# A change to a kernel

A Trainium2 kernel in raw Bass. Each change is traced through the code before it is run; then its result is given, and at the end why.

## The inputs

From the reference program:

~~~python
kernel_name = 'mk_recurrent_d2_jaxref_r8_2ba5a2'
~~~

The reference program's inputs, by name, type and shape:

~~~text
L0_attn_x: float32 [2, 1024, 128]
L0_attn_Wq: float32 [128, 128]
L0_attn_bq: float32 [128]
L0_attn_Wk: float32 [128, 128]
L0_attn_bk: float32 [128]
L0_attn_Wv: float32 [128, 128]
L0_attn_bv: float32 [128]
L0_attn_Wp: float32 [128, 128]
L0_attn_bp: float32 [128]
L0_attn_bias_table: float32 [249, 16]
L0_attn_temperature: float32 [1]
L0_ffn_router_w: float32 [8, 128]
L0_ffn_expert_bias: float32 [8]
L0_ffn_w1: float32 [8, 256, 128]
L0_ffn_w3: float32 [8, 256, 128]
L0_ffn_w2: float32 [8, 128, 256]
L0_ffn_sw1: float32 [2, 256, 128]
L0_ffn_sw3: float32 [2, 256, 128]
L0_ffn_sw2: float32 [2, 128, 256]
L1_attn_W_Q: float32 [128, 128]
L1_attn_W_K: float32 [128, 128]
L1_attn_W_V: float32 [128, 128]
L1_attn_W_O: float32 [128, 128]
L1_ffn_ln1_w: float32 [128]
L1_ffn_ln1_b: float32 [128]
L1_ffn_ln2_w: float32 [128]
L1_ffn_ln2_b: float32 [128]
L1_ffn_smha_sim: float32 [128, 8]
L1_ffn_smha_gates: float32 [8]
L1_ffn_q_proj: float32 [8, 128, 128]
L1_ffn_k_proj: float32 [8, 128, 128]
L1_ffn_v_proj: float32 [8, 128, 128]
L1_ffn_o_proj: float32 [8, 128, 128]
L1_ffn_moe_sim: float32 [128, 8]
L1_ffn_moe_gates: float32 [8]
L1_ffn_w1: float32 [8, 128, 128]
L1_ffn_w2: float32 [8, 128, 128]
~~~

## The kernel

This version passes the check below. Parts that the changes do not touch are left out, as marked.

~~~python
import math
from contextlib import ExitStack
import concourse.bass as bass
from concourse import mybir
F32 = mybir.dt.float32
BF16 = mybir.dt.bfloat16
F32R = mybir.dt.float32r
ALU = mybir.AluOpType
ACT = mybir.ActivationFunctionType
AX = mybir.AxisListType
P = 128
C = 128
BATCH, SEQ = 2, 1024
TOK = BATCH * SEQ
NT = TOK // P
NC = TOK // 512
HEADS, HD = 16, 8
HG = 4
NG = HEADS // HG
GROUPS = BATCH * NG
KT = SEQ // P
PARTS = 3
PAIRS = HG // 2
HALVES = 2 * GROUPS
ROWS = 6 * HD
TROWS = ROWS + PARTS
Q_ROWS = ((0, 0, 3), (1, 3, 2), (2, 5, 1))
K_ROWS = ((0, 3), (3, 2), (5, 1))
RING = 4
# ... lines 30 to 32 left out
DREV = 384
# ... lines 34 to 52 left out
def s_units(layer, H):
    h = H % 2
    out = []
    for q in ((2, 3, 0, 1) if h == 0 else (4, 5, 6, 7)):
        width = SEQ if layer == 0 else (q + 1) * P
        for kh in range(2):
            w = min(512, width - 512 * kh)
            if w > 0:
                out += [("S", H, 2 * pr + hh, q, kh, w) for pr in range(PAIRS) for hh in range(2)]
# ... lines 62 to 67 left out
def s_stream(layer):
    stream, late, ends = [], [], []
    for H in range(HALVES):
        for n, what in enumerate(s_units(layer, H)):
# ... lines 72 to 75 left out
        ends.append(len(stream))
        late += [("K", H, COMBINE_AFTER), ("M", H, MAX_AFTER)]
    return stream + [(name, K) for name, K, k in late], ends
# ... lines 79 to 82 left out
def s_plan(layer):
    stream, ends = s_stream(layer)
    marks = [min(ends[H] + lead(layer, H), len(stream)) if H + 1 < HALVES else len(stream) for H in range(HALVES)]
    plan = []
    for H in range(HALVES):
        part = stream[marks[H]:marks[H + 1] if H + 1 < HALVES else len(stream)]
# ... lines 89 to 94 left out
                t_done += 512 - steps[i][1]
            here[i].append(what)
            done += cost(what)
        if layer == 1 and H == HALVES - 1:
            here[5].append(("C",))
        plan.append(here)
    return stream[:marks[0]], plan
def ring_of(layer):
    first, plan = s_plan(layer)
    place, n = {}, 0
    for what in first + [w for H in plan for step in H for w in step]:
        if what[0] != "K":
            place[what] = n
            n += 1
    return place, n
def block_net(nc, a, out):
    ctx = ExitStack()
    with ctx:
        def sb(name, shape, dt=F32):
            return ctx.enter_context(nc.sbuf_tensor(name, shape, dt))
        def sem(name):
            return ctx.enter_context(nc.semaphore(name))
        def dram(name, shape, dt):
            return nc.dram_tensor(name, shape, dt).ap()
# ... lines 119 to 125 stand in the diff
            return PS[:, n * 512 + lo:n * 512 + hi]
        xT = sb("xT", [P, TOK])
        xnT = sb("xnT", [P, TOK])
        n1T = sb("n1T", [P, TOK])
        ident = sb("ident", [P, P])
# ... lines 131 to 136 stand in the diff
        mask_qk = sb("mask_qk", [P, P], BF16)
        sum_col = sb("sum_col", [P, 32])
        prefer = sb("prefer", [P, EXP])
        wq = sb("wq", [P, 2, C])
        wk = sb("wk", [P, 2, C])
        wv = sb("wv", [P, 2, C])
        wo = sb("wo", [P, 2, NG, C])
        router = sb("router", [P, 3, 32])
        simsq = sb("simsq", [P, 2, EXP])
        cols = sb("cols", [P, 10])
        bvb = sb("bvb", [P, C])
        erow = sb("erow", [P, 3, EXP])
        small = sb("small", [P, 10, NT])
        gl = sb("gl", [P, 3, 160])
        combT = sb("combT", [P, P])
        mx = sb("mx", [P, 2, 2, 2 * 2 * 4])
        mneg = sb("mneg", [P, 2, 16])
        mrest = sb("mrest", [P, 2, 16])
        mparts = sb("mparts", [P, 2, 48], BF16)
        mrow = sb("mrow", [48, 2, P], BF16)
        sums = sb("sums", [P, 2, 16])
        rsums = sb("rsums", [P, 2, 16])
        with ExitStack() as over:
            def part(name, kib, dt=F32R):
# ... lines 161 to 163 left out
            part("below_x_lo", 8, F32)
            x_lo = part("x_lo", 8)
            part("below_e", 48, F32)
            e_hi_lo = part("e_hi_lo", 16)
            m_hi = part("m_hi", 8)
            w12_hi = part("w12_hi", 8)
            part("below_g", 4, F32)
            g_hi_lo = part("g_hi_lo", 16)
            w_hi_lo = part("w_hi_lo", 12)
            fw_lo = part("fw_lo", 24)
        arena = sb("arena", [P, 144 * 256])
        fw = sb("fw", [P, 6 * 1024])
        def at(kib, size):
            return arena[:, kib * 256:(kib + size) * 256]
        def bf(kib, size):
            return at(kib, size).bitcast(BF16)
        q_at = [4 * G for G in range(GROUPS)]
        k_at = [48, 52, 56, 60, 32, 36, 40, 44]
        Qs = [bf(k, 4).rearrange("p (r t) -> p r t", r=PAIRS) for k in q_at]
        Ks = [bf(k, 4).rearrange("p (r t) -> p r t", r=PAIRS) for k in k_at]
        ones_rows = bf(62, 2)[0:32 * PARTS, :]
        V = at(64, 8).rearrange("p (g k c) -> p g k c", g=GROUPS, k=KT)
        sT1 = at(64, 8)
        Vst = at(72, 8).rearrange("p (s k j c) -> p s k j c", s=2, k=KT, j=HG)
# ... lines 188 to 194 stand in the diff
        lrow = at(140, 2)
        q32, k32 = at(80, 8), at(88, 8)
        qsp = bf(100, 12).rearrange("p (a t) -> p a t", a=PARTS)
        ksp = bf(112, 12).rearrange("p (a t) -> p a t", a=PARTS)
        gate_tmp = at(129, 3)
        gate1_tmp = at(132, 3)
        RB = [fw[:, 0:1024].rearrange("p (s q) -> p s q", s=2), at(136, 4).rearrange("p (s q) -> p s q", s=2)]
        def gate_bufs(n):
            tmp = gate1_tmp if n == 1 else gate_tmp
            return [tmp[:, k * 128:(k + 1) * 128].rearrange("p (t e) -> p t e", e=EXP) for k in range(4)] + [
                tmp[:, 512:640].rearrange("p (e t) -> p e t", e=EXP)]
        stats = gate_tmp[:, 640:736].rearrange("p (t n) -> p t n", t=NT)
        tblr = at(124, 5)[0:HEADS, 0:REL]
        dfull = at(124, 5)[0:HEADS, 256:256 + DREV]
        dpart = at(124, 5)[0:HEADS, 640:1216].bitcast(BF16).rearrange("h (a n) -> h a n", a=PARTS)
        cwb = at(100, 16).rearrange("p (s t) -> p s t", s=2)
        fw0 = fw[:, 0:1536].rearrange("p (s n) -> p s n", s=2)
        fa = fw[:, 2048:3072].rearrange("p (s n) -> p s n", s=2)
        fg = fw[:, 3072:5120].rearrange("p (s n) -> p s n", s=4)
        x_r = [x_hi, x_lo]
        g_r = [g_hi_lo[:, 2048 * h:2048 * (h + 1)].rearrange("p (s n) -> p s n", s=4) for h in range(2)]
        w_r = w_hi_lo[:, :].rearrange("p (s h n) -> p s h n", s=2, h=2)
        fwo = fw[:, 3 * 1024:4 * 1024].rearrange("p (e c) -> p e c", e=EXP)
# ... lines 218 to 250 left out
        qk_stored = [[sem(f"qk_stored{l}{b}") for b in range(BATCH)] for l in range(2)]
        drev_ready, drev_stored = sem("drev_ready"), sem("drev_stored")
# ... lines 253 to 267 left out
        h_ld = [sem(f"h_ld{s}") for s in range(2)]
# ... lines 269 to 308 left out
        def _(sp):
# ... lines 310 to 312 left out
            first = [(dst[:, 0, :], a[name]) for dst, name in ((wq, "L0_attn_Wq"), (wk, "L0_attn_Wk"), (wv, "L0_attn_Wv"))]
            first += [(cols[:, k:k + 1], a[name].rearrange("(p a) -> p a", a=1)) for k, name in enumerate(("L0_attn_bq", "L0_attn_bk"))]
            first += [(temp, a["L0_attn_temperature"].partition_broadcast(P)), (bvb[:, :], a["L0_attn_bv"].partition_broadcast(P)),
                      (erow[:, 0, :], a["L0_ffn_expert_bias"].partition_broadcast(P))]
            assert len(first) == FIRST_LOADS
            for dst, src in first:
# ... lines 319 to 326 left out
            late += [(cols[:, k:k + 1], a[name].rearrange("(p a) -> p a", a=1)) for k, name in enumerate((
                "L0_attn_bp", "L1_ffn_ln1_w", "L1_ffn_ln1_b", "L1_ffn_ln2_w", "L1_ffn_ln2_b"), 2)]
            late += [(dst[:, 1, :], a[name]) for dst, name in ((wq, "L1_WQT"), (wk, "L1_WKT"), (wv, "L1_WVT"))]
            for l, name in enumerate(("L0_attn_Wp", "L1_WOT")):
                w_v = a[name].rearrange("(g j d) c -> j d g c", g=NG, j=HG)
                late += [(wo[32 * j:32 * j + HD, l, :, :], w_v[j]) for j in range(HG)]
            assert len(late) == LATE_LOADS
            for dst, src in late:
                sp.dma_start(dst, src).then_inc(late_in, 16)
            def store_qk(l, b):
                sp.wait_ge(split_done, 4 * l + 2 * b + 1)
                for part, row, times in Q_ROWS:
                    src = qsp[:, part, b * SEQ:(b + 1) * SEQ]
                    for n in range(times):
                        dst = bass.AP(tensor=q_dram[l].tensor, offset=(b * HEADS * ROWS + (row + n) * HD) * SEQ,
                                      ap=[[ROWS * SEQ, HEADS], [SEQ, HD], [1, SEQ]])
                        sp.dma_start(dst, src).then_inc(qk_stored[l][b], 16)
                sp.wait_ge(split_done, 4 * l + 2 * b + 2)
                for row, parts in K_ROWS:
                    for n in range(parts):
                        dst = bass.AP(tensor=k_dram[l].tensor, offset=(b * HEADS * TROWS + (row + n) * HD) * SEQ,
                                      ap=[[TROWS * SEQ, HEADS], [SEQ, HD], [1, SEQ]])
                        sp.dma_start(dst, ksp[:, n, b * SEQ:(b + 1) * SEQ]).then_inc(qk_stored[l][b], 16)
            def load_stacks(l, n):
                for hh in range(2):
                    for dr, rows, at_ in ((q_dram[l], ROWS, q_at), (k_dram[l], TROWS, k_at)):
                        src = bass.AP(tensor=dr.tensor, offset=(2 * n * HG + hh) * rows * SEQ,
                                      ap=[[SEQ, rows], [2 * rows * SEQ, 2 * PAIRS], [1, SEQ]])
                        dst = bf(at_[2 * n], 8)[64 * hh:64 * hh + rows, :].rearrange("p (r t) -> p r t", r=2 * PAIRS)
                        sp.dma_start(dst, src).then_inc(att[l][f"ld{n}"], 16)
# ... lines 357 to 365 stand in the diff
                if H:
                    sp.wait_ge(A["m_ld"], 64 * H)
                for j in range(HG):
                    row, first = 64 * (j % 2) + ROWS, 12 * (PAIRS * (j % 2) + j // 2)
                    dst = Qs[G][row:row + PARTS, j // 2, 512 * h:512 * (h + 1)].rearrange("p (q t) -> p q t", t=P)
                    sp.dma_start(dst, mrow[first:first + 12, H % 2, :]).then_inc(A["m_ld"], 16)
            def sums_out(l, H):
                sp.wait_ge(att[l]["o_ev"], H + 1)
                sp.dma_start(sums[:, H % 2, :], Osb[HD:P:32, H % 2, :].rearrange("j (c e) -> j c e", e=16))\
                    .then_inc(att[l]["sum_in"], 16)
            def sums_back(l, H):
                A = att[l]
                sp.wait_ge(A["sum_inv"], H + 1)
                sp.dma_start(sum_dram[l][H].rearrange("j (c e) -> (j c) e", e=16), rsums[:, H % 2, :]).then_inc(A["sum_out"], 16)
                sp.wait_ge(A["sum_out"], 16 * (H + 1))
                if H >= 1:
                    sp.wait_ge(A["r_done"], H)
                src = bass.AP(tensor=sum_dram[l].tensor, offset=H * HG * 512, ap=[[512, HG], [0, 32], [1, 512]])
                sp.dma_start(RB[l][:, H % 2, :], src).then_inc(A["rb_in"], 16)
            def attention_feed(l, between=None):
                A = att[l]
                max_rows(l, 0)
                for H in range(HALVES):
                    if H >= 1:
                        sums_out(l, H - 1)
                    if l == 0 and H % 2 == 1 and H // 2 + 2 < GROUPS:
                        sp.wait_ge(A["st_ps"], HG * steps_before(l, H))
                        load_bias(H // 2 + 2)
                    if l == 1 and H + 1 < HALVES:
                        max_rows(l, H + 1)
                    if H >= 1:
                        sums_back(l, H - 1)
                    if l == 0 and H + 1 < HALVES:
                        max_rows(l, H + 1)
                    if between and H == HALVES - 1:
                        between()
                sums_out(l, HALVES - 1)
                sums_back(l, HALVES - 1)
            sp.wait_ge(ones_set, 1)
            for l in range(2):
                dst = bass.AP(tensor=k_dram[l].tensor, offset=ROWS * SEQ, ap=[[TROWS * SEQ, GROUPS * HG], [SEQ, PARTS], [1, SEQ]])
                sp.dma_start(dst, ones_rows).then_inc(ones_stored, 16)
            for b in range(BATCH):
                store_qk(0, b)
# ... lines 410 to 417 stand in the diff
            for b in range(BATCH):
                sp.wait_ge(qk_stored[0][b], 16 * 12)
            sp.wait_ge(ones_stored, 16 * 2)
            comb_rows = comb_dram[0].rearrange("(e t) k -> e (t k)", e=EXP)
            def load_gate(e, slot):
                sp.dma_start(cwb[:, slot, :], comb_rows[e].partition_broadcast(P)).then_inc(f_c[slot], 16)
            load_gate(0, 1)
            def next_expert(n, slot, routed, first=False):
                sp.wait_ge(wlo_made, n + 1)
                sp.dma_start(fw0[:, slot, 0:768], a["ffn_w"][n + 2]).then_inc(f_w[slot], 16)
                if routed:
                    if not first:
                        sp.wait_ge(gw_made, n * 8)
                    load_gate(n + 1, slot)
            next_expert(0, 0, True, True)
            next_expert(1, 1, True)
            with sp.Fori(0, 2) as it:
                next_expert(it * 2 + 2, 0, True)
                next_expert(it * 2 + 3, 1, True)
            next_expert(6, 0, True)
# ... lines 438 to 444 stand in the diff
            load_bias(1)
            load_stacks(0, 3)
            attention_feed(0)
            sp.wait_ge(att[0]["r_done"], HALVES)
            sp.wait_ge(y_ev, NC)
            for n_, name in enumerate(("q_proj", "k_proj", "v_proj", "o_proj", "w1", "w2")):
                sp.dma_start(fw[:, n_ * 1024:(n_ + 1) * 1024].rearrange("p (e c) -> p e c", e=EXP),
                             a["L1_ffn_" + name].rearrange("e c h -> c e h")).then_inc(fw_in, 16)
            store_qk(1, 0)
            sp.wait_ge(qk_stored[1][0], 16 * 12)
            load_stacks(1, 0)
            load_stacks(1, 1)
            store_qk(1, 1)
            sp.wait_ge(z_ready, 12)
            sp.wait_ge(qk_stored[1][1], 16 * 12)
            load_stacks(1, 2)
            load_stacks(1, 3)
            rows = [comb_dram[n].rearrange("(e t) k -> e (t k)", e=EXP) for n in (1, 2)]
            def load_rw(n, *experts):
                for e in experts:
                    sp.dma_start(rwb[e], rows[n][e].partition_broadcast(P)).then_inc(rw_in[e], 16)
            def load_first_rw():
                sp.wait_ge(att[1]["ring_free"], place[1]["C",] + 1)
                sp.dma_start(comb_dram[1], combT[:, :]).then_inc(comb_stored, 16)
                sp.wait_ge(comb_stored, 32)
                sp.wait_ge(att[1]["st_ps"], HG * steps_before(1, 12))
                load_rw(0, 0, 1, 2, 3, 4, 5)
            attention_feed(1, load_first_rw)
            sp.wait_ge(att[1]["st_ps"], HG * steps_before(1, HALVES))
            load_rw(0, 6, 7)
            sp.wait_ge(cb_ev, 2)
            sp.dma_start(comb_dram[2], combT[:, :]).then_inc(comb_stored, 16)
            sp.wait_ge(comb_stored, 48)
            load_rw(1, *range(EXP))
            o_v = out.rearrange("b (t p) c -> p (b t) c", p=P)
            for c in range(NC):
                sp.wait_ge(fin_ev, c + 1)
                sp.dma_start(o_v[:, 4 * c:4 * c + 4, :], otok[:, 4 * c:4 * c + 4, :]).then_inc(stored, 16)
            sp.wait_ge(stored, 16 * NC)
        @block.gpsimd
        def _(pool):
            own = Chain(pool, pool_own)
            g = nc.gpsimd
            g.memset(wo[:, :, :, :], 0.0).then_inc(zero_done, 1)
            g.memset(router[:, :, :], 0.0).then_inc(zero_done, 1)
            for e in range(EXP):
# ... lines 491 to 497 stand in the diff
                    (ident, [[-1, P]], 0, 1, ALU.not_equal, 1.0),
                    (identb, [[-1, P]], 0, 1, ALU.not_equal, 1.0),
                    (flip, [[1, P]], -(P - 1), 1, ALU.not_equal, 1.0),
# ... lines 501 to 512 stand in the diff
            ins.then_inc(const_done, 1)
            def attention(l):
                A = att[l]
                pool.wait_ge(v_ev, 4 * (l + 1))
                def stage(G):
                    if G >= 2:
                        pool.wait_ge(A["av_done"], steps_before(l, 2 * (G - 1)))
                    src = V[:, G, :, :].rearrange("p k (j c) -> p k j c", j=HG)
                    g.tensor_copy(Vst[:, G % 2, :, :, 0:HD], src).then_inc(A["v_staged"], 1)
                def max_parts(H):
                    par = H % 2
                    if two_halves(l, H):
                        pool.wait_ge(A["mx_ready"], two_before(l, H))
                        src = mneg[:, par, :]
                    else:
                        pool.wait_ge(A["ring_free"], last_s(l, H))
                        src = mx[:, par, 0, :]
                    part = [mparts[:, par, :].rearrange("p (h a c) -> p h a c", h=HG, a=PARTS)[:, :, a, :] for a in range(PARTS)]
                    src = src.rearrange("p (h c) -> p h c", h=HG)
                    rest = mrest[:, par, :].rearrange("p (h c) -> p h c", h=HG)
                    own.link(g.tensor_copy(part[0], src))
                    own.link(g.tensor_tensor(rest, src, part[0], ALU.subtract))
                    own.link(g.tensor_copy(part[1], rest))
                    g.tensor_tensor(part[2], rest, part[1], ALU.subtract).then_inc(A["mp_ready"], 1)
                def normalise(H):
                    G, h = H // 2, H % 2
                    pool.wait_ge(A["rb_in"], 16 * (H + 1))
                    g.tensor_tensor(OT[:, G, 512 * h:512 * (h + 1)], Osb[:, h, :], RB[l][:, h, :], ALU.mult).then_inc(A["r_done"], 1)
                stage(0)
                max_parts(0)
                for H in range(HALVES):
                    if H % 2 == 0 and H // 2 + 1 < GROUPS:
# ... lines 545 to 555 left out
            for c in range(NC):
                part = slice(512 * c, 512 * (c + 1))
# ... lines 558 to 580 left out
            for c in range(NC):
                part = slice(512 * c, 512 * (c + 1))
# ... lines 583 to 585 left out
        def _(act):
            s = nc.scalar
            def copies(first, dst, count_from):
                for c in range(NC):
                    act.wait_ge(tr_ps, count_from + c + 1)
                    s.activation(dst(c), bank(first + c), ACT.Copy).then_inc(tr_ev, 1)
            def split_hi(l, b):
                part = slice(b * SEQ, (b + 1) * SEQ)
                for n, (src, dst) in enumerate(((q32, qsp), (k32, ksp))):
                    act.wait_ge(q_ev if n == 0 else k_ev, 4 * l + 2 * b + 2)
                    s.activation(dst[:, 0, part], src[:, part], ACT.Copy).then_inc(hi_done, 1)
                for n, (src, dst) in enumerate(((q32, qsp), (k32, ksp))):
# ... lines 598 to 606 left out
            def attention(l):
# ... lines 608 to 614 left out
                for H in range(HALVES):
                    for i, (kt, off) in enumerate(t_steps(l, H)):
# ... lines 617 to 619 left out
                        for j in range(HG):
# ... lines 621 to 640 left out
            for b in range(BATCH):
# ... lines 642 to 648 left out
            for c in range(NC):
                part = slice(512 * c, 512 * (c + 1))
# ... lines 651 to 654 left out
            def g_hi(base, u, gated):
                U = base + u
                if gated:
                    act.wait_ge(gw_made, U - 7)
                else:
                    act.wait_ge(g_made, U + 1)
                if not (isinstance(U, int) and U < 4):
                    act.wait_ge(y_done, U - 3)
# ... lines 663 to 680 left out
            for b in range(BATCH):
# ... lines 682 to 692 left out
            for b in range(BATCH):
# ... lines 694 to 706 left out
            for c in range(NC):
                act.wait_ge(att[1]["pj_ps"], c + 1)
                if c == 0:
                    act.wait_ge(att[1]["v_staged"], GROUPS)
                s.activation(sT1[:, 512 * c:512 * (c + 1)], bank(c), ACT.Copy).then_inc(att[1]["pj_ev"], 1)
            with act.Fori(0, BATCH) as b:
# ... lines 713 to 722 left out
                for qt in range(KT):
# ... lines 724 to 729 left out
                    if qt in (6, 7):
                        half = qt - 6
                        act.wait_ge(o1_ps, b * 2 + half + 1)
                        s.activation(attnT[:, bass.ds(b * SEQ + 512 * half, 512)], bank(6 + half), ACT.Copy).then_inc(o1_ev, 1)
# ... lines 734 to 745 left out
            for c in range(NC):
                part = slice(512 * c, 512 * (c + 1))
# ... lines 748 to 750 left out
            with act.Fori(0, BATCH) as b:
# ... lines 752 to 769 left out
        def _(dve):
# ... lines 771 to 792 left out
            def split_rest(l, b):
                part = slice(b * SEQ, (b + 1) * SEQ)
                for n, (src, dst) in enumerate(((q32, qsp), (k32, ksp))):
                    dve.wait_ge(hi_done, 4 * l + 2 * b + n + 1)
                    v.tensor_tensor(src[:, part], src[:, part], dst[:, 0, part], ALU.subtract).then_inc(rest_done, 1)
                for n, (src, dst) in enumerate(((q32, qsp), (k32, ksp))):
# ... lines 799 to 861 left out
            def attention(l):
                A = att[l]
                def sequence(units):
                    for what in units:
# ... lines 866 to 872 left out
                        U = place[l][what]
                        dve.wait_ge(A["ring_full"], U + 1)
                        if what[0] == "S":
                            _, H, j, q, kh, w = what
                            n = 8 * (j % 2) + 4 * (j // 2) + q % 4
                            v.reduce_max(mx[:, H % 2, kh, n:n + 1], bank(U % RING, 0, w), axis=AX.X, negate=True).then_inc(A["ring_free"], 1)
                        elif what[0] == "M":
# ... lines 880 to 882 left out
                            v.tensor_copy(mrow[:, H % 2, :], bank(U % RING, 0, P)[0:48, :]).then_inc(A["ring_free"], 1)
                        else:
                            v.tensor_copy(combT[:, :], bank(U % RING, 0, P)).then_inc(A["ring_free"], 1)
# ... lines 886 to 910 left out
            def values(l, first):
                for c in range(NC):
                    dve.wait_ge(v_ps, 4 * l + c + 1)
                    b, k0 = c // 2, 4 * (c % 2)
                    dst = V[:, b * NG:(b + 1) * NG, k0:k0 + 4, :].rearrange("p g k c -> p k g c")
                    src = bank(first + c).rearrange("p (k g c) -> p k g c", k=4, g=NG)
                    if l == 0:
                        bias = bvb[:, :].rearrange("p (g c) -> p g c", g=NG).unsqueeze(1).to_broadcast([P, 4, NG, 32])
# ... lines 919 to 921 left out
            for b in range(BATCH):
# ... lines 923 to 933 left out
            own.link(v.tensor_scalar(dfull[:, DREV - 1 - REL:DREV - 1], tblr[:, :], tblr[:, 0:1], qscale[0:HEADS, :],
                                     ALU.subtract, ALU.mult))
            own.link(v.tensor_copy(dpart[:, 0, :], dfull[:, :]))
            own.link(v.tensor_tensor(dfull[:, :], dfull[:, :], dpart[:, 0, :], ALU.subtract))
            own.link(v.tensor_copy(dpart[:, 1, :], dfull[:, :]))
            v.tensor_tensor(dpart[:, 2, :], dfull[:, :], dpart[:, 1, :], ALU.subtract).then_inc(drev_ready, 1)
            dve.wait_ge(lg_ps, 1)
            dve.wait_ge(const_done, 1)
            lg = gate_bufs(0)[0]
            own.link(v.tensor_copy(by_tile(lg[:, :, :].rearrange("p t e -> p (t e)")), logits_of(2)[:, :, :, 0:EXP]))
            own.link(v.tensor_tensor(lg[:, :, :], lg[:, :, :], per_expert(erow[:, 0, :]), ALU.add))
            gate(0)
            dve.wait_ge(gate_exp, 1)
            own.link(v.tensor_scalar(gl[:, 0, 0:2 * EXP], gl[:, 0, 0:2 * EXP], 1.0, None, ALU.add))
            own.link(v.reciprocal(erow[:, 1:3, :].rearrange("p a e -> p (a e)"), gl[:, 0, 0:2 * EXP]))
            v.tensor_tensor(simsq[:, :, :], router[:, 1:3, 0:EXP], router[:, 1:3, 0:EXP], ALU.mult).then_inc(gneg, 1)
            def g_lo(base, u):
                U = base + u
                dve.wait_ge(ghi_made, U + 1)
                v.tensor_tensor(g_r[1][:, u % 4, :], fg[:, u % 4, :], g_r[0][:, u % 4, :], ALU.subtract).then_inc(glo_made, 1)
            def ffn_units(n, n_term, base, slot, kind):
                start = n_term + base
                for u in range(8):
                    if u >= 2:
                        g_lo(start, u - 2)
                    elif not (isinstance(start, int) and start == 0):
                        g_lo(start - 8, u + 6)
                    dve.wait_ge(a_made, start + u + 1)
                    if not (isinstance(start, int) and start + u < 4):
                        dve.wait_ge(glo_made, start + u - 3)
                    v.tensor_tensor(fg[:, u % 4, :], bank(2 * (u % 2) + 1), fa[:, u % 2, :], ALU.mult).then_inc(g_made, 1)
                    if u == 4 and not (isinstance(n, int) and n == FFN_SEQ - 1):
                        weights_lo(n + 1, 1 - slot)
            dve.wait_ge(drev_stored, 16 * PARTS * BATCH)
            ffn_experts(dve, ffn_units)
            for u in (6, 7):
                g_lo(72, u)
            attention(0)
            for c in range(NC):
                dve.wait_ge(att[0]["pj_ps"], c + 1)
                part = slice(512 * c, 512 * (c + 1))
                dve.wait_ge(y_ev, c + 1)
                own.link(v.scalar_tensor_tensor(n1T[:, part], bank(c), bp, n1T[:, part], ALU.add, ALU.mult))
                v.tensor_tensor(xT[:, part], xT[:, part], n1T[:, part], ALU.add).then_inc(att[0]["pj_ev"], 1)
            layer_norm(2, xtok, ztok, lambda c: dve.wait_ge(tr_ev, 8 + c + 1))
            for b in range(BATCH):
                for c in (2 * b, 2 * b + 1):
                    dve.wait_ge(q_ps, 4 + c + 1)
                    v.tensor_scalar(q32[:, 512 * c:512 * (c + 1)], bank(c), 1.0 / math.sqrt(HD), None, ALU.mult).then_inc(q_ev, 1)
                split_rest(1, b)
            values(1, 0)
            dve.wait_ge(z_ready, 8)
            layer_norm(3, ztok, zz)
            gate_raw(1)
            attention(1)
            dve.wait_ge(att[1]["pj_ev"], NC)
            with dve.Fori(0, BATCH) as b:
                own.enter(b, 16)
                tok = bass.ds(b * SEQ, SEQ)
                for e in range(EXP + 1):
# ... lines 994 to 1034 left out
                for c in range(2):
                    sl = bass.ds(b * SEQ + 512 * c, 512)
# ... lines 1037 to 1042 left out
            with dve.Fori(0, BATCH) as b:
                for u in range(2 * EXP + 2):
# ... lines 1045 to 1048 left out
                    if u < 2 * EXP:
# ... lines 1050 to 1054 left out
                        v.tensor_tensor(gg[:, u % 4, :], ga[:, u % 4, :], rwb[e][:, bass.ds(b * SEQ + 512 * c, 512)], ALU.mult).then_inc(i_g, 1)
                dve.wait_ge(i_used, b * 16 + 16)
                for c in range(2):
                    sl = bass.ds(b * SEQ + 512 * c, 512)
                    v.tensor_tensor(hsT[:, sl], bank(4 + c), hsT[:, sl], ALU.add).then_inc(moe_ev, 1)
            for c in range(NC):
                part = slice(512 * c, 512 * (c + 1))
# ... lines 1062 to 1065 left out
        def _(pe):
            def mm(out_, lhsT, rhs, start=True, stop=True):
                return nc.tensor.matmul(out_, lhsT, rhs, start=start, stop=stop)
            def split_mm(out_, w, x, start=True, stop=True):
                mm(out_, w[0], x[0], start=start, stop=False)
                mm(out_, w[0], x[1], start=False, stop=False)
                return mm(out_, w[1], x[0], start=False, stop=stop)
            def transposes(src, first, ready):
                for c in range(NC):
                    ready(c)
                    for k in range(4):
                        ins = nc.tensor.transpose(bank(first + c, P * k, P * (k + 1)), src(4 * c + k), ident[:, :])
                    ins.then_inc(tr_ps, 1)
            def project_qk(l, q_first, k_first, ready):
                for b in range(BATCH):
                    for w, first, done in ((wq, q_first, q_ps), (wk, k_first, k_ps)):
                        for c in (2 * b, 2 * b + 1):
                            ready(c)
                            mm(bank(first + c), w[:, l, :], xnT[:, 512 * c:512 * (c + 1)]).then_inc(done, 1)
            def project_v(l, first, ready):
                for c in range(NC):
                    ready(c)
                    for k in range(4):
                        t = 4 * c + k
                        ins = mm(bank(first + c, P * k, P * (k + 1)), xnT[:, t * P:(t + 1) * P], wv[:, l, :])
                    ins.then_inc(v_ps, 1)
            def comb_T(n, b_):
                pe.wait_ge(comb_ready, n + 1)
                nc.tensor.transpose(bank(b_, 0, P), gate_bufs(n)[4][:, :, :].rearrange("p e t -> p (e t)"), ident[:, :]).then_inc(cb_ps, 1)
            def gate_rows(n, srcT, b_rows, b_out):
                if n:
                    pe.wait_ge(sq_ready, n)
                sq = zz.rearrange("p t c -> p (t c)")
                for c in range(NC):
                    part = slice(512 * c, 512 * (c + 1))
                    dst = PS[32 * c:32 * (c + 1), 512 * b_rows:512 * (b_rows + 1)]
                    ins = mm(dst, router[:, n, :], srcT[:, part], stop=not n)
                    if n:
                        ins = mm(dst, sum_col[:, :], sq[:, part], start=False)
                ins.then_inc(rows_ps, 1)
                if n:
                    pe.wait_ge(gneg, 1)
                    mm(bank(5, 0, EXP), ones[:, :], simsq[:, n - 1, :])
                pe.wait_ge(rows_ev, n + 1)
                for k in range(4):
                    ins = nc.tensor.transpose(bank(b_out, P * k, P * (k + 1)), lrow[:, P * k:P * (k + 1)], ident[:, :])
# ... lines 1112 to 1121 stand in the diff
                    dst = bank(U % RING, 0, w)
                    biased = l == 0 and q < 2 and kh == 1
                    masked = l == 1 and q // 4 == kh
                    ins = mm(dst, Qs[G][row:row + ROWS, pr, q * P:(q + 1) * P], Ks[G][row:row + ROWS, pr, 512 * kh:512 * kh + w],
                             stop=not (biased or masked))
# ... lines 1127 to 1137 stand in the diff
                        return
                    U = place[l][what]
                    if what[0] == "S":
                        _, H, j, q, kh, w = what
                        if what == s_units(l, H)[0] and H % 4 == 0:
                            pe.wait_ge(A[f"ld{H // 4}"], 64)
                        if l == 0 and H % 2 == 0 and q < 2:
                            pe.wait_ge(h_ld[H // 2 % 2], 64 * (H // 4 + 1))
                    elif what[0] == "M":
                        pe.wait_ge(A["mp_ready"], what[1] + 1)
                    else:
                        pe.wait_ge(comb_ready, 2)
                    if U >= RING:
                        pe.wait_ge(A["ring_free"], U - RING + 1)
                    if what[0] == "S":
                        s_unit(U, what)
                    elif what[0] == "M":
                        mm(bank(U % RING, 0, P)[0:48, :], mparts[:, what[1] % 2, :], identb[:, :]).then_inc(A["ring_full"], 1)
                    else:
                        nc.tensor.transpose(bank(U % RING, 0, P), gate_bufs(1)[4][:, :, :].rearrange("p e t -> p (e t)"),
                                            ident[:, :]).then_inc(A["ring_full"], 1)
                def st_step(H, i, j):
                    kt, off = t_steps(l, H)[i]
                    G, h, pr, row = H // 2, H % 2, j // 2, 64 * (j % 2)
                    m = HG * (steps_before(l, H) + i) + j
                    if m >= 3:
                        pe.wait_ge(A["e_done"], m - 2)
                    w = 512 - off
                    q0 = 512 * h + off
# ... lines 1167 to 1184 stand in the diff
                    kt, off = steps[i]
                    G = H // 2
                    n = steps_before(l, H) + i
                    pe.wait_ge(A["e_done"], HG * (n + 1))
                    if i == 0:
                        pe.wait_ge(A["v_staged"], G + 1)
                        if H:
                            pe.wait_ge(A["o_ev"], H)
                    for j in range(HG):
                        ins = mm(PS[32 * j:32 * (j + 1), 7 * 512 + off:8 * 512], Vst[:, G % 2, kt, j, :],
                                 Pr[:, (HG * n + j) % 8, 0:512 - off], start=i == 0, stop=i == len(steps) - 1)
                    ins.then_inc(A["av_done"], 1)
                for what in first_units[l]:
                    ring_unit(what)
                if l == 0:
                    pe.wait_ge(y_ev, NC)
                before = None
                for H in range(HALVES):
                    pe.wait_ge(A["m_ld"], 64 * (H + 1))
                    for i in range(len(t_steps(l, H))):
                        todo = unit_plan[l][H][i]
                        n = len(todo)
                        for j in range(HG):
                            st_step(H, i, j)
                            if j == 2 and before:
                                av_step(*before)
                            for what in todo[n * j // HG:n * (j + 1) // HG]:
# ... lines 1212 to 1215 left out
                for c in range(NC):
                    pe.wait_ge(A["r_done"], (8, 8, 15, 16)[c])
                    for g in range(NG):
                        ins = mm(bank(c), wo[:, l, g, :], OT[:, (c // 2) * NG + g, 512 * (c % 2):512 * (c % 2 + 1)],
                                 start=g == 0, stop=g == NG - 1)
# ... lines 1221 to 1238 left out
            def down(start, u, slot, first, last):
                pe.wait_ge(glo_made, start + u + 1)
                w0 = 512 + 128 * (u % 2)
                split_mm(bank(4 + u // 2), [w_r[:, slot, h, w0:w0 + 128] for h in range(2)],
                         [g_r[h][:, u % 4, :] for h in range(2)], start=first and u % 2 == 0,
                         stop=last and u % 2 == 1).then_inc(y_done, 1)
# ... lines 1245 to 1278 left out
            with pe.Fori(0, BATCH) as b:
# ... lines 1280 to 1287 left out
                for c in range(2):
                    for k in range(4):
                        ins = nc.tensor.transpose(bank(6 + c, P * k, P * (k + 1)), vT[:, (4 * c + k) * P:(4 * c + k + 1) * P], ident[:, :])
                    ins.then_inc(vt_ps, 1)
                pe.wait_ge(vt_ev, b * 4 + 4)
                def scores(qt):
# ... lines 1294 to 1297 left out
                    for k0 in range(0, w, 512):
                        k1 = min(w, k0 + 512)
                        ins = mm(PS[:, lo + k0:lo + k1], qT[:, qt * P:(qt + 1) * P], kT[:, k0:k1], stop=k1 != w)
                    ins = mm(PS[:, lo + w - P:lo + w], identb[:, :], mask_qk[:, :], start=False)
                    ins.then_inc(s1_ps, 1)
                def p_transposes(qt):
# ... lines 1304 to 1306 left out
                    for k in range(qt + 1):
                        ins = nc.tensor.transpose(PS[:, 2048 + k * P:2048 + (k + 1) * P], P1[qt % 2][:, k * P:(k + 1) * P], ident[:, :])
                    ins.then_inc(pt_ps, 1)
                def values(half):
                    pe.wait_ge(pt_ev, b * KT + 4 * half + 4)
                    for kt in range(4 * half + 4):
                        off = max(0, kt - 4 * half) * P
                        ins = mm(bank(6 + half, off, 512), vtok[:, kt, :], PT[:, kt, off:512], start=kt == 0, stop=kt == 4 * half + 3)
# ... lines 1315 to 1324 left out
                for e in range(EXP):
                    pe.wait_ge(ox_made, b * EXP + e + 1)
                    for c in range(2):
                        ins = mm(bank(c), fwo[:, e, :], Xe[e % 2][:, 512 * c:512 * (c + 1)], start=e == 0, stop=e == EXP - 1)
# ... lines 1329 to 1338 left out
            with pe.Fori(0, BATCH) as b:
                for u in range(2 * EXP + LAG):
                    if u < 2 * EXP:
# ... lines 1342 to 1344 left out
                        split_mm(bank(u % 4), [w_e_hi[4][:, e, :], w_e_lo[4][:, e, :]],
                                 [n2_r[h][:, bass.ds(b * SEQ + 512 * c, 512)] for h in range(2)]).then_inc(i_ps, 1)
# ... lines 1347 to 1352 left out
            for c in range(NC):
                pe.wait_ge(fin_x, c + 1)
                for k in range(4):
                    t = 4 * c + k
                    ins = nc.tensor.transpose(bank(c, P * k, P * (k + 1)), hsT[:, t * P:(t + 1) * P], ident[:, :])
# ... lines 1358 to 1362 left out
def kernel(**inputs):
# ... lines 1364 to 1384 left out
    out = nc.dram_tensor("out_x", (BATCH, SEQ, C), F32, kind="ExternalOutput").ap()
# ... lines 1386 to 1388 left out
~~~

## The check

Each version is built for the chip and then run in the instruction-level simulator with its race detector on. The run must end, and the outputs must be finite and agree with the reference within bounds. A version can fail by a data race, a semaphore race, a deadlock, NaN or inf, wrong values, a read of memory that it has not written, or a refusal by the build. The simulator fills memory that was never written with NaN and refuses most reads of bytes that still belong to an earlier tile.

## Change 1, to the kernel above

~~~diff
--- before.py
+++ after.py
@@ -119,7 +119,7 @@
         q_dram = [dram(f"q_dram{l}", (GROUPS * HG, ROWS, SEQ), BF16) for l in range(2)]
         k_dram = [dram(f"k_dram{l}", (GROUPS * HG, TROWS, SEQ), BF16) for l in range(2)]
         sum_dram = [dram(f"sum_dram{l}", (HALVES, HG, 512), F32) for l in range(2)]
-        drev_dram = dram("drev_dram", (GROUPS, HG, PARTS, DREV), BF16)
+        drev_dram = dram("drev_dram", (GROUPS, HG, 2, PARTS, DREV), BF16)
         comb_dram = [dram(f"comb_dram{n}", (P, P), F32) for n in range(3)]
         PS = ctx.enter_context(nc.psum_tensor("PS", [P, 8 * 512], F32))
         def bank(n, lo=0, hi=512):
@@ -131,6 +131,7 @@
         ones = sb("ones", [P, P])
         identb = sb("identb", [P, P], BF16)
         flip = sb("flip", [P, P], BF16)
+        flip_sw = sb("flip_sw", [P, P], BF16)
         identb_sw = sb("identb_sw", [P, P], BF16)
         mask_kq_sw = sb("mask_kq_sw", [P, P], BF16)
         mask_kq = sb("mask_kq", [P, P], BF16)
@@ -188,7 +189,7 @@
         Pr = at(80, 16).rearrange("p (s q) -> p s q", s=8)
         Osb = at(96, 4).rearrange("p (s q) -> p s q", s=2)
         OT = at(100, 32).rearrange("p (g q) -> p g q", g=GROUPS)
-        Hst = bf(132, 12).rearrange("p (s j a c) -> p s j a c", s=2, j=HG, a=PARTS)
+        Hst = bf(132, 12).rearrange("p (s r x c) -> p s r x c", s=2, r=PAIRS, x=2 * PARTS)
         xtok = at(32, 8).rearrange("p (t c) -> p t c", t=NT)
         ztok = at(40, 8).rearrange("p (t c) -> p t c", t=NT)
         zz = at(132, 8).rearrange("p (t c) -> p t c", t=NT)
@@ -357,9 +358,10 @@
             def load_bias(G):
                 parity = G % 2
                 for j in range(HG):
-                    src = bass.AP(tensor=drev_dram.tensor, offset=G * (HG * PARTS * DREV) + j * PARTS * DREV,
-                                  ap=[[1, P], [DREV, PARTS], [1, 256]])
-                    sp.dma_start(Hst[:, parity, j, :, :], src).then_inc(h_ld[parity], 16)
+                    row = 64 * (j % 2)
+                    src = bass.AP(tensor=drev_dram.tensor, offset=(G * HG + j) * 2 * PARTS * DREV,
+                                  ap=[[1, 64], [DREV, 2 * PARTS], [1, 256]])
+                    sp.dma_start(Hst[row:row + 64, parity, j // 2, :, :], src).then_inc(h_ld[parity], 16)
             def max_rows(l, H):
                 A, G, h = att[l], H // 2, H % 2
                 sp.wait_ge(A["ring_free"], place[l]["M", H] + 1)
@@ -410,8 +412,9 @@
             sp.wait_ge(drev_ready, 1)
             for part in range(PARTS):
                 for b in range(BATCH):
-                    dst = drev_dram[b * NG:(b + 1) * NG, :, part, :].rearrange("g j n -> (g j) n")
-                    sp.dma_start(dst, dpart[:, part, :]).then_inc(drev_stored, 16)
+                    for half in range(2):
+                        dst = drev_dram[b * NG:(b + 1) * NG, :, half, part, 0:DREV - 64 * half].rearrange("g j n -> (g j) n")
+                        sp.dma_start(dst, dpart[:, part, 64 * half:DREV]).then_inc(drev_stored, 16)
             sp.wait_ge(cb_ev, 1)
             sp.dma_start(comb_dram[0], combT[:, :]).then_inc(comb_stored, 16)
             sp.wait_ge(comb_stored, 16)
@@ -438,7 +441,7 @@
             next_expert(7, 1, False)
             load_stacks(0, 0)
             load_stacks(0, 2)
-            sp.wait_ge(drev_stored, 16 * PARTS * BATCH)
+            sp.wait_ge(drev_stored, 16 * PARTS * BATCH * 2)
             sp.wait_ge(y_done, 8 * FFN_SEQ)
             load_bias(0)
             load_stacks(0, 1)
@@ -491,7 +494,7 @@
                 g.memset(prefer[:, e:e + 1], float(EXP - e))
             own.link(g.memset(sum_col[:, :], 0.0))
             g.memset(sum_col[:, EXP:EXP + 1], 1.0)
-            for t_ in (ident, identb, flip, mask_kq, mask_qk, identb_sw, mask_kq_sw):
+            for t_ in (ident, identb, flip, flip_sw, mask_kq, mask_qk, identb_sw, mask_kq_sw):
                 g.memset(t_[:, :], 0.0)
             own.link(g.memset(ones[:, :], 1.0))
             for t_, pattern, base, mult, op, fill in (
@@ -501,12 +504,14 @@
                     (mask_kq, [[1, P]], 0, -1, ALU.is_ge, NEG),
                     (mask_qk, [[-1, P]], 0, 1, ALU.is_ge, NEG),
                     (identb_sw, [[-1, P]], P // 2, 1, ALU.not_equal, 1.0),
+                    (flip_sw, [[1, P]], -(P // 2 - 1), 1, ALU.not_equal, 1.0),
                     (mask_kq_sw, [[1, P]], P // 2, -1, ALU.is_ge, NEG)):
                 ins = g.affine_select(out=t_[:, :], in_=t_[:, :], compare_op=op, fill=fill, base=base,
                                       pattern=pattern, channel_multiplier=mult)
             own.link(ins)
             for t_, pattern, base, mult, op, fill in (
                     (identb_sw[:, :], [[-1, P]], -P // 2, 1, ALU.not_equal, 1.0),
+                    (flip_sw[:, :], [[1, P]], -(P + P // 2 - 1), 1, ALU.not_equal, 1.0),
                     (mask_kq_sw[0:P // 2, :], [[1, P]], -P // 2, -1, ALU.is_ge, NEG)):
                 ins = g.affine_select(out=t_, in_=t_, compare_op=op, fill=fill, base=base,
                                       pattern=pattern, channel_multiplier=mult)
@@ -1112,10 +1117,19 @@
                 ins.then_inc(lg_ps, 1)
             def attention(l):
                 A = att[l]
-                def mask(out_, row, weights, moving):
-                    for n, (w_, m_) in enumerate(zip(weights, moving)):
-                        ins = mm(out_, w_[row:row + 64, :], m_[row:row + 64, :], start=False, stop=n == 1)
+                def half_rows(row, natural, swapped):
+                    return [(natural, swapped)[(half + row // 64) % 2][row:row + 64, :] for half in range(2)]
+                def add_rows(out_, permutation, first, moving, last):
+                    for half in range(2):
+                        c0 = first[half]
+                        ins = mm(out_[c0:c0 + 64], permutation[half][:, c0:c0 + 64], moving[half], start=False, stop=last and half == 1)
                     return ins
+                def add_columns(out_, weights, permutation, first, last):
+                    for half in range(2):
+                        c0 = first[half]
+                        ins = mm(out_[:, c0:c0 + 64], weights[half], permutation[half][:, c0:c0 + 64], start=False, stop=last and half == 1)
+                    return ins
+                FLIPPED, STRAIGHT = (64, 0), (0, 64)
                 def s_unit(U, what):
                     _, H, j, q, kh, w = what
                     G, pr, row = H // 2, j // 2, 64 * (j % 2)
@@ -1127,11 +1141,11 @@
                     if biased:
                         h0 = 256 if q == 0 else 384
                         for part in range(PARTS):
-                            ins = mm(bank(U % RING, h0, 512), flip[:, :], Hst[:, G % 2, j, part, 0:512 - h0], start=False, stop=part == PARTS - 1)
+                            rows = [Hst[row:row + 64, G % 2, pr, PARTS * half + part, 0:512 - h0] for half in range(2)]
+                            ins = add_rows(bank(U % RING, h0, 512), half_rows(row, flip, flip_sw), FLIPPED, rows, part == PARTS - 1)
                     if masked:
-                        order = (identb, identb_sw) if row == 0 else (identb_sw, identb)
-                        masks = (mask_kq, mask_kq_sw) if row == 0 else (mask_kq_sw, mask_kq)
-                        ins = mask(bank(U % RING, w - P, w), row, masks, order)
+                        ins = add_columns(bank(U % RING, w - P, w), half_rows(row, mask_kq, mask_kq_sw),
+                                          half_rows(row, identb, identb_sw), STRAIGHT, True)
                     ins.then_inc(A["ring_full"], 1)
                 def ring_unit(what):
                     if what[0] == "K":
@@ -1167,18 +1181,18 @@
                     b_ = 4 + m % 3
                     extra = []
                     if l == 0 and h == 0 and kt == KT - 2:
-                        extra = [(0, Hst[:, G % 2, j, part, 0:P]) for part in range(PARTS)]
+                        extra = [(0, part, 0) for part in range(PARTS)]
                     if l == 0 and h == 0 and kt == KT - 1:
-                        extra = [(q * P, Hst[:, G % 2, j, part, P * (1 - q):P * (2 - q)]) for q in range(2) for part in range(PARTS)]
+                        extra = [(q * P, part, P * (1 - q)) for q in range(2) for part in range(PARTS)]
                     masked = l == 1 and kt * P == q0
                     ins = mm(bank(b_, 0, w), Ks[G][row:row + TROWS, pr, kt * P:(kt + 1) * P],
                              Qs[G][row:row + TROWS, pr, q0:q0 + w], stop=not (extra or masked))
-                    for n, (c0, lhsT) in enumerate(extra):
-                        ins = mm(bank(b_, c0, c0 + P), lhsT, flip[:, :], start=False, stop=n == len(extra) - 1)
+                    for n, (c0, part, x0) in enumerate(extra):
+                        weights = [Hst[row:row + 64, G % 2, pr, PARTS * half + part, x0:x0 + P] for half in range(2)]
+                        ins = add_columns(bank(b_, c0, c0 + P), weights, half_rows(row, flip, flip_sw), FLIPPED, n == len(extra) - 1)
                     if masked:
-                        order = (identb, identb_sw) if row == 0 else (identb_sw, identb)
-                        masks = (mask_kq, mask_kq_sw) if row == 0 else (mask_kq_sw, mask_kq)
-                        ins = mask(bank(b_, 0, P), row, order, masks)
+                        ins = add_rows(bank(b_, 0, P), half_rows(row, identb, identb_sw), STRAIGHT,
+                                       half_rows(row, mask_kq, mask_kq_sw), True)
                     ins.then_inc(A["st_ps"], 1)
                 def av_step(H, i):
                     steps = t_steps(l, H)
~~~

### Trace

1. The diff in order.
 - `drev_dram` gains a dimension of 2 before PARTS.
 - `flip_sw`, a `[128,128]` BF16 tile, is new (256 B per partition).
 - `Hst` is re-viewed as (s=2, r=2, x=6, c=256).
 - `load_bias` loads 64 partitions with six rows per head; semaphore `h_ld`.
 - The `drev_dram` store becomes two DMAs per (part, b); semaphore `drev_stored`.
 - SP's wait on `drev_stored` becomes `16 * PARTS * BATCH * 2`.
 - Pool clears `flip_sw` and fills it with two `affine_select`s.
 - PE's `mask` is replaced by `half_rows`, `add_rows` and `add_columns`. `s_unit` (banks `U % RING`) and `st_step` (banks 4 to 6) use them.

2. Size of `Hst`. `bf(132, 12)` is 6144 BF16 elements. The new shape needs 2*2*6*256 = 6144. The old one needed 2*4*3*256 = 6144, so the view fits the same bytes.

3. Does `load_bias` read DRAM that is never written? Half 0 stores `dpart[:, part, 0:384]` in columns 0..383. Half 1 stores `dpart[:, part, 64:384]` in columns 0..319. The load `[[1, 64], [DREV, 6], [1, 256]]` reaches at most 63+255 = 318 in each row. Both halves are written that far. The offset `(G*HG + j)*2*PARTS*DREV` matches the new tensor, and row index `PARTS*half + part` matches the (2, PARTS) order.

4. Which partitions of `Hst` are read? For j=0 and 2, row is 0 and r is 0 and 1; for j=1 and 3, row is 64. The four DMAs fill all 128 partitions of both r slots. PE reads `Hst[row:row+64, G%2, pr, ...]` with the same row and pr, so every read byte is written. There are still four increments of 16, so PE's `64 * (H // 4 + 1)` still counts one whole load.

5. Is the flip right for each half? Originally out[m] received drev at p = 127-m.
 - Row 0, half 0: `flip[0:64, 64:128]`, p+m = 127, giving m = 127-p.
 - Row 0, half 1: `flip_sw[0:64, 0:64]`, p+m = 63; the logical row is p+64, so m = 127-(p+64).
 - Row 64, half 0: `flip_sw[64:128, 64:128]`, from base `-(P + P // 2 - 1)` = -191, so p+m = 191; the logical row is p-64 and m = 127-(p-64).
 - Row 64, half 1: `flip[64:128, 0:64]`, p+m = 127, with logical row p.
 All four agree, and `FLIPPED = (64, 0)` selects the right columns each time.

6. The causal mask. With row 64 and half 0, `half_rows` picks the swapped tables. `identb_sw[64:128, 0:64]` has its one at p = c+64, and the matching `mask_kq_sw` rows stand for logical rows 0 to 63. Half 1 picks the natural tables, with columns 64 to 127. Each output column gets its one mask row. In `add_rows` the output moves to partitions 0:64 or 64:128, again from the identity columns of that half.

7. Are the new matmuls legal? `add_rows` has a K=64 stationary operand at partition 0 or 64, a moving operand on the same partitions, and output at PSUM partition 0 or 64. The Trainium skill puts tile positions at 0/32/64/96, matching the operands' starts. The two halves of one unit share row group `row`, as the opening score matmul does, so no second row tile enters that bank within the unit. `start=False` adds to columns whose bits the opening matmul set.

8. Pool's order for `flip_sw`. The memset comes before `own.link(g.memset(ones...))`, the first select before `own.link(ins)`, and the second select after it. The last select is still `mask_kq_sw`, which carries `const_done`. All writes to `flip_sw` cover all partitions, so each core rewrites its own sixteen.

9. Who else uses `drev_stored`? The store loop now issues 3*2*2 = 12 DMAs, each `.then_inc(drev_stored, 16)`, for a total of 192. SP waits for 96*2 = 192 before `load_bias(0)`, which is complete. DVE has its own wait, printed just before `ffn_experts(dve, ffn_units)`: `dve.wait_ge(drev_stored, 16 * PARTS * BATCH)`. No hunk touches it, so it still asks for 96. Before the change 96 was the whole sum; now it is half.

10. Can different increments meet that wait? SP issues the twelve stores back to back, with no wait between them. The Trainium skill's DMA page says that completion is not FIFO per issuing engine, and that two DMAs in flight sharing one semaphore can let a wait pass on the later one's engine completions. So 96 may come from stores of part 0 and half of part 1, or from a mixture with partial counts of later stores. The wait does not name a fixed set of increments, whichever order the stores land in.

11. What was the wait guarding? `dpart` lies in `at(124, 5)`, from float 640 to 1216, that is 126.5 to 128.75 KiB of the arena. After the wait DVE runs FFN units, whose `g_lo` writes `g_r[1]`, the upper half of `g_hi_lo`. `g_hi_lo` belongs to the overlaid `part` region; its base depends on the left-out lines 161 to 163, so the exact overlap cannot be printed here. If it covers `dpart`, the remaining six stores may still be reading bytes that DVE overwrites. SP's own 192 wait comes only after `next_expert(7, 1, False)`, so it does not order those early DVE writes.

12. Could another wait order the twelve stores before DVE's check? SP's following `wait_ge(cb_ev, 1)` and `comb_stored` wait hold SP, not DVE. SP waits on `drev_stored` only later, and DVE's wait is met independently of it. Nothing closes the ambiguity. It is no hang: 96 is reached and passed.

13. Weighing. The layout, permutations, masks and shapes hold. The stale 96 on DVE is a certain ambiguity: twelve unordered increments of 16 against a threshold of half the sum. A possible overwrite of `dpart` follows from the same line, but later, at the first overlapping write. The forecast is that the race detector objects first to the semaphore wait.

Verdict before the run: it fails with a semaphore race (chance of passing: 4 in 100).

### Result

The version failed with a semaphore race.

~~~text
SemaphoreRace: DVE (I-4330) waits for semaphore $136 drev_stored >= 96, which can be met by SP (I-121) (incremented it to 16), SP (I-122) (incremented it to 32), SP (I-123) (incremented it to 48), SP (I-124) (incremented it to 64), SP (I-125) (incremented it to 80), SP (I-126) (incremented it to 96) and also by SP (I-127) (incremented it to 112), SP (I-128) (incremented it to 128), SP (I-129) (incremented it to 144), SP (I-130) (incremented it to 160), SP (I-131) (incremented it to 176), SP (I-132) (incremented it to 192): on hardware the wait may pass after either.
~~~

## Why change 1 failed

Another version passed the same check. Against the failing version:

~~~diff
--- before.py
+++ after.py
@@ -969,7 +969,7 @@
                     v.tensor_tensor(fg[:, u % 4, :], bank(2 * (u % 2) + 1), fa[:, u % 2, :], ALU.mult).then_inc(g_made, 1)
                     if u == 4 and not (isinstance(n, int) and n == FFN_SEQ - 1):
                         weights_lo(n + 1, 1 - slot)
-            dve.wait_ge(drev_stored, 16 * PARTS * BATCH)
+            dve.wait_ge(drev_stored, 16 * PARTS * BATCH * 2)
             ffn_experts(dve, ffn_units)
             for u in (6, 7):
                 g_lo(72, u)
@@ -1121,8 +1121,9 @@
                     return [(natural, swapped)[(half + row // 64) % 2][row:row + 64, :] for half in range(2)]
                 def add_rows(out_, permutation, first, moving, last):
                     for half in range(2):
-                        c0 = first[half]
-                        ins = mm(out_[c0:c0 + 64], permutation[half][:, c0:c0 + 64], moving[half], start=False, stop=last and half == 1)
+                        ends = last and half == 1
+                        rows = slice(0, P) if ends else slice(first[half], first[half] + 64)
+                        ins = mm(out_[rows], permutation[half][:, rows], moving[half], start=False, stop=ends)
                     return ins
                 def add_columns(out_, weights, permutation, first, last):
                     for half in range(2):
~~~

`drev_stored` is incremented by SP's store loop. Change 1 added `for half in range(2)`, so 3*2*2 = 12 stores each carry `.then_inc(drev_stored, 16)`, and the total rises from 96 to 192. SP's own wait was raised to `16 * PARTS * BATCH * 2`. DVE's wait before `ffn_experts` stayed at `16 * PARTS * BATCH` = 96. The stores are issued with no wait between them, so any six could make up 96, as could a mixture of partial counts. The message says this: DVE (I-4330) can be met by I-121 to I-126 and also by I-127 to I-132.

In the kernel before the change, six stores made exactly 96, so the same line meant that all had landed.

Hunk 1 of the repair, `dve.wait_ge(drev_stored, 16 * PARTS * BATCH * 2)`, asks for 192. Only all twelve stores together reach that, so it cures the fault. Hunk 2 makes the last matmul of `add_rows`, the one with `stop=True`, write all 128 output rows instead of 64. It touches no semaphore, and the runs shown do not tell whether it was needed as well.

The rule that decides is the message's: a wait must not be satisfiable by an increment that it did not count and that is ordered neither after the wait nor after the increments that it counted. The Trainium skill's DMA page supports it, since completion is not FIFO per issuing engine and DMAs sharing a semaphore can let a wait pass early. On a chip DVE could therefore run on while stores still read `dpart`. Whether it then overwrites `dpart` depends on the overlay base, which is left out, so harm is unclear (not run).

The trace in hindsight. Step 9 decided it: twelve stores give 192, while DVE still asks for 96. Step 10 drew the ambiguity from that count, and the message confirms it with six increments up to 96 and six more up to 192. Step 11 leaves open whether `g_r[1]` covers `dpart` (126.5 to 128.75 KiB); it rests on the left-out lines of `part`, and the result does not settle it. Step 12's finding that the later 192 wait on SP does not protect DVE agrees with the message.

To carry over. When a change adds DMAs that increment one semaphore, recount the total and check each wait on that semaphore on each engine. A wait left at the old total can be met by different stores where the added ones are ordered neither after the wait nor after the stores that it counted, because DMA completion is not FIFO per issuing engine.
